# A change to a kernel

A Trainium2 kernel in raw Bass. Each change is traced through the code before it is run; then its result is given, and at the end why.

## The inputs

From the reference program:

~~~python
kernel_name = 'mk_perceiver_d1_seqx_r4_670a15'
~~~

The reference program's inputs, by name, type and shape:

~~~text
x: float32 [4, 256, 256]
ctx_1024: float32 [4, 4096, 256]
L0_xattn_w1_w: float32 [256, 256]
L0_xattn_w1_b: float32 [256]
L0_xattn_w2_w: float32 [256, 512]
L0_xattn_w2_b: float32 [256]
L0_attn_q_w: float32 [256, 256]
L0_attn_q_b: float32 [256]
L0_attn_k_w: float32 [256, 256]
L0_attn_k_b: float32 [256]
L0_attn_v_w: float32 [256, 256]
L0_attn_v_b: float32 [256]
L0_attn_o_w: float32 [256, 256]
L0_attn_o_b: float32 [256]
L0_ffn_gate_w: float32 [8, 256]
L0_ffn_wg: float32 [8, 1024, 256]
L0_ffn_wu: float32 [8, 1024, 256]
L0_ffn_wd: float32 [8, 256, 1024]
~~~

## The kernel

This version passes the check below. Parts that the changes do not touch are left out, as marked.

~~~python
import concourse.bass as bass
from concourse import mybir
from contextlib import ExitStack
F32 = mybir.dt.float32
F32R = mybir.dt.float32r
I32 = mybir.dt.int32
ALU = mybir.AluOpType
ACT = mybir.ActivationFunctionType
X_AXIS = mybir.AxisListType.X
P = 128
BATCH, NTOK, D = 4, 256, 256
KEYS = 4096
TOK = BATCH * NTOK
TILES = TOK // P
TPB = NTOK // P
DUOS = TILES // 2
DC = D // P
KT = KEYS // P
BANK = 512
TPG = BANK // P
CHUNKS = KEYS // BANK
PIECES = KEYS // BANK
PAIR = 2
PAIRS = KT // PAIR
HEADS, DH, WIN = 16, 16, 64
HPC = P // DH
SEEN = [P, P + WIN]
KEY0 = [0, P - WIN]
UNITS = [(t, hc) for t in range(2) for hc in range(DC)]
GROUPS = [HPC * (t + 1) // 4 for t, _ in UNITS]
GROUP0 = [sum(GROUPS[:u]) for u in range(len(UNITS))]
E, INNER, TOPK = 8, 1024, 2
IC = INNER // P
MAT = D * INNER // P
NMAT = 3
MATGROUPS = MAT // BANK
SLOT_TILES = (TOK * TOPK + E * (P - 1)) // P
SLOTS = SLOT_TILES * P
ROW = D + 2
RESULTS = TOK * TOPK
WARM = 8
EPS = 1e-5
LOWEST = -3.0e38
MASKED = -1.0e30
FIRST = 1
EPB = E // BATCH
PPB = EPB * NMAT
GPB = PPB * MATGROUPS
BESIDE = 2
WAITING = BESIDE * CHUNKS // MATGROUPS
GPB_ACT = GPB - MATGROUPS
def perceiver(nc, x, ctx, w1_w, w1_b, w2_w, w2_b, q_w, q_b, k_w, k_b, v_w, v_b, o_w, o_b,
              gate_w, wg, wu, wd, out):
    stack = ExitStack()
    with stack:
        def sb(name, cols, dt=F32):
            return stack.enter_context(nc.sbuf_tensor(name, [P, cols], dt))
        def sem(name):
            return stack.enter_context(nc.semaphore(name))
        wt_dram = nc.dram_tensor("turned_weights", [E, P, NMAT * MAT], F32).ap()
        xg_dram = nc.dram_tensor("rows_by_expert", [SLOTS, ROW], F32).ap()
        y_dram = nc.dram_tensor("results_by_token", [RESULTS + P, D], F32).ap()
# ... lines 63 to 65 left out
        def cut(region, widths):
            at, parts = 0, []
            for w in widths:
                parts.append(region[:, at:at + w])
                at += w
            assert at <= region.shape[1], (at, region.shape)
            return parts
# ... lines 73 to 82 left out
        qT, kT, x2nT = [r.rearrange("p (c n) -> p c n", c=DC) for r in (qT_f, kT_f, x2nT_f)]
        v_tok = v_f.rearrange("p (t d) -> p t d", t=TILES)
# ... lines 85 to 107 left out
        def two_parts(name, cols):
            return [stack.enter_context(nc.sbuf_tensor(f"{name}_{part}", [P, cols], F32R)) for part in ("high", "low")]
# ... lines 110 to 120 left out
        vwT = sb("vwT", DC * D)[:, :].rearrange("p (c n) -> p c n", c=DC)
# ... lines 122 to 128 left out
        earlier = sb("earlier", P)
# ... lines 130 to 134 left out
        vbr = sb("vb_rows", D)
# ... lines 136 to 169 left out
        before = sb("chosen_before", TILES * E)[:, :].rearrange("p (t e) -> p t e", t=TILES)
# ... lines 171 to 179 left out
        psum = stack.enter_context(nc.psum_tensor("psum", [P, 8 * BANK], F32))
        bank = [psum[:, n * BANK:(n + 1) * BANK] for n in range(8)]
# ... lines 182 to 190 left out
        dve_step = sem("dve_step")
        var_ready, sd_ready, xn_ready = sem("var_ready"), sem("sd_ready"), sem("xn_ready")
        setup_done, setup_act, setup_dve = sem("setup_done"), sem("setup_act"), sem("setup_dve")
# ... lines 194 to 201 left out
        w_turned, w_out, waiting_out = sem("w_turned"), sem("w_out"), sem("waiting_out")
        oT_ready = sem("oT_ready")
        fused_done, x1_ready = sem("fused_done"), sem("x1_ready")
        p2_done, proj_done, p2_act, p2_dve = sem("p2_done"), sem("proj_done"), sem("p2_act"), sem("p2_dve")
        zeroed = sem("zeroed")
        q_ready, v_ready = sem("q_ready"), sem("v_ready")
        local_done, row_max, bias_ready, local_exp = sem("local_done"), sem("row_max"), sem("bias_ready"), sem("local_exp")
# ... lines 209 to 245 left out
        N_CONST = 12
# ... lines 247 to 256 left out
            def load_ctx(b, n, quarters):
                src = ctx[bass.ds(b, 1)].rearrange("a (p t) d -> p (a t) d", p=P)
                for q in quarters:
                    t = slice(q * KT // 4, (q + 1) * KT // 4)
                    sp.dma_start(ctx_sb[n][:, t, :], src[:, t, :]).then_inc(ctx_loaded[n][q], 16)
            def load_piece(b, k):
                e = b * EPB + k // NMAT
                m = k % NMAT
                if m < 2:
                    src = (wg, wu)[m][bass.ds(e, 1)].rearrange("a (c p) n -> p (a c) n", p=P)
                    dst = w_nat[k % 2].rearrange("p (c n) -> p c n", c=IC)
                else:
                    src = wd[bass.ds(e, 1)].rearrange("a (c p) n -> p (a c) n", p=P)
                    dst = w_nat[k % 2].rearrange("p (c n) -> p c n", c=DC)
                sp.dma_start(dst, src).then_inc(w_loaded[k % 2], 16)
            def store_piece(b, k):
                e = b * EPB + k // NMAT
                m = k % NMAT
                if k == WAITING:
                    sp.wait_ge(waiting_out, b * MATGROUPS + MATGROUPS)
                else:
                    sp.wait_ge(w_out, b * GPB_ACT + (k + 1 - (k > WAITING)) * MATGROUPS + FIRST)
                sp.dma_start(wt_dram[bass.ds(e, 1), :, m * MAT:(m + 1) * MAT].rearrange("a p n -> p (a n)"),
                             w_turn[k % 2]).then_inc(w_stored[k % 2], 16)
# ... lines 281 to 305 left out
            def expert_rows(j):
                e = sp.value_load(owner[0:1, bass.ds(j, 1)], min_val=0, max_val=E - 1)
                return wt_dram[bass.ds(e, 1), :, :].rearrange("a p n -> p (a n)")
            def load_rows(j, n, waits):
                if waits:
                    sp.wait_ge(xgT_ready, j - 1)
                sp.dma_start(xg[n], xg_dram[bass.ds(j * P, P), :]).then_inc(xg_loaded[n], 16)
            def load_up(j, n, waits):
                rows = expert_rows(j)
                if waits:
                    sp.wait_ge(low_ready, (j - 1) * 4)
                sp.dma_start(w_up[n], rows[:, 0:2 * MAT]).then_inc(up_loaded[n], 16)
            def load_down(j, n, waits):
                rows = expert_rows(j)
                if waits:
                    sp.wait_ge(y_done, j - 1)
                sp.dma_start(w_down[n], rows[:, 2 * MAT:3 * MAT]).then_inc(down_loaded[n], 16)
# ... lines 323 to 356 left out
        def _(pool):
# ... lines 358 to 412 left out
            for n in range(2):
                pool.wait_ge(w_stored[n], 16 * E * NMAT // 2 + FIRST)
            nc.gpsimd.memset(v_own_f, 0.0).then_inc(zeroed, 1)
            for hc in range(DC):
                nc.gpsimd.memset(local[DC + hc][:, :, 0:KEY0[1]], 0.0).then_inc(zeroed, 1)
            pool.dma_start(xg_dram.rearrange("(t p) d -> p t d", p=P),
                           no_row[:, :].rearrange("p (a d) -> p a d", a=1).broadcast_to([P, SLOT_TILES, ROW])).then_inc(zero_stored, 16)
            pool.wait_ge(p2_act, 4 + DC)
            def local_queries(b, u):
                t, hc = UNITS[u]
                src = qT[:, hc, bass.ds(b * NTOK + t * P, P)].rearrange("p (a n) -> p a n", a=1).broadcast_to([P, HPC, P])
                own = head_rows[:, :].rearrange("p (h a) -> p h a", a=1).broadcast_to([P, HPC, P])
                nc.gpsimd.tensor_tensor(q_own[u % 2], src, own, ALU.mult).then_inc(q_ready, 1)
            def local_norm(b, u):
                t = UNITS[u][0]
                pool.wait_ge(inv_ready, b * len(UNITS) + u + 1)
                part = local[u][:, :, KEY0[t]:KEY0[t] + SEEN[t]]
                nc.gpsimd.tensor_tensor(part, part, hinv[:, u, :].rearrange("p (h a) -> p h a", a=1).broadcast_to([P, HPC, SEEN[t]]),
                                        ALU.mult).then_inc(normed, 1)
            def local_batch(b, more):
                for u in range(len(UNITS)):
                    if u < 3 or more:
                        local_norm(b if u < 3 else b + 1, (u + 1) % 4)
                    if u < 1 or more:
                        pool.wait_ge(local_done, b * len(UNITS) + u + 2 + FIRST)
                        local_queries(b if u < 1 else b + 1, (u + 3) % 4)
            local_queries(0, 0)
# ... lines 440 to 442 left out
            local_queries(0, 2)
            pool.wait_ge(p2_act, 4 + 3 * DC)
            with pool.Fori(0, BATCH - 1) as b:
                local_batch(b, True)
            local_batch(BATCH - 1, False)
            pool.wait_ge(localpv_done, BATCH * len(UNITS) + FIRST)
            for n in range(TOPK):
                nc.gpsimd.iota(rows[n][:, :, D + 1], pattern=[[P * TOPK, TILES]], base=n, channel_multiplier=TOPK,
# ... lines 451 to 460 left out
            def store_results(j, n, before):
                pool.wait_ge(y_ready, j + 1)
                if before is not None:
                    pool.wait_ge(y_stored[1 - n], before)
                if j is not 0:
                    pool.wait_ge(paused, j)
                nc.gpsimd.tensor_tensor(pool_pause[:, 0:1], zeros[:, 0:1], zeros[:, 0:1], ALU.add).then_inc(paused, 1)
                pool.indirect_dma_start(
                    out=y_dram, out_offset=bass.IndirectOffsetOnAxis(ap=target[n][:, :], axis=0),
                    in_=yt[n], in_offset=None).then_inc(y_stored[n], 16)
# ... lines 471 to 477 left out
        def _(act):
            def deviation(k, s):
                two = slice(2 * s, 2 * s + 2)
                act.wait_ge(var_ready, k * DUOS + s + 1)
                nc.scalar.activation(sd[:, two], mv[:, two, 1], ACT.Sqrt, bias=eps_c[:, :]).then_inc(sd_ready, 1)
            def turned_norm(k, dst, banks, done, at, out):
                deviation(k, 0)
                for s in range(DUOS):
                    if s + 1 < DUOS:
                        deviation(k, s + 1)
                    act.wait_ge(done, at + s)
                    copy(dst[:, :, 2 * s * P:(2 * s + 2) * P], bank[banks[s]].rearrange("p (c n) -> p c n", c=DC)).then_inc(out, 1)
            def copy(dst, src):
                return nc.scalar.activation(dst, src, ACT.Copy)
# ... lines 492 to 509 left out
            with act.Fori(0, BATCH // 2) as i:
                for n in range(2):
                    b = i * 2 + n
                    def expert_out(g):
                        k = g // MATGROUPS
                        if g % MATGROUPS == 0:
                            act.wait_ge(w_stored[k % 2], b * (16 * PPB // 2) + 16 * (k // 2) + FIRST)
                        act.wait_ge(w_turned, b * GPB + g + 1 + FIRST)
                        copy(w_turn[k % 2][:, (g % MATGROUPS) * BANK:(g % MATGROUPS + 1) * BANK], bank[4 + g % 2]).then_inc(w_out, 1)
                    def ctx_out(ch):
                        for c in range(DC):
                            act.wait_ge(ctx_turned, b * (CHUNKS * DC) + (ch * DC + c + 1))
                            if c == 0 and ch < 2:
                                act.wait_ge(pv_done, b * PAIRS + FIRST)
                            elif c == 0:
                                act.wait_ge(scores_done, b * (CHUNKS * TPB) + (ch - 1) * TPB + FIRST)
                            copy(ctxT_hi[:, ch % 2, c, :], bank[c]).then_inc(ctxT_high, 1)
                    def probs(k):
                        for t in range(TPB):
                            part = scores[t][:, k * (KEYS // PIECES):(k + 1) * (KEYS // PIECES)]
                            nc.scalar.activation(part, part, ACT.Exp, bias=nmax[:, t:t + 1],
                                                 accum_out=lpart[:, t, k:k + 1]).then_inc(exp_done, 1)
                    def values_high(g):
                        if g >= 4:
                            act.wait_ge(pv_done, b * PAIRS + g - 3 + FIRST)
                        copy(val_hi[:, g % 4], ctx_sb[n][:, g * PAIR:(g + 1) * PAIR, :]).then_inc(val_high[1], 1)
                    ctx_out(0)
                    for ch in range(CHUNKS):
                        if ch + 1 < CHUNKS:
                            ctx_out(ch + 1)
                        for g in range(BESIDE * ch, BESIDE * (ch + 1)):
                            expert_out(g)
                    act.wait_ge(max_ready, b * TPB + TPB)
                    act.wait_ge(x1_ready, b + FIRST)
                    probs(0)
                    values_high(1)
                    probs(1)
                    for g in range(PAIRS):
                        act.wait_ge(probs_turned, b * PAIRS + g + 1 + FIRST)
                        act.wait_ge(pv_done, b * PAIRS + max(g - 1, 0) + FIRST)
                        copy(pT_hi[:, g % 2], bank[g % 2].rearrange("p (k n) -> p k n", k=PAIR)).then_inc(probsT_high, 1)
                        if g % 2 == 0 and g // 2 + 2 < PIECES:
                            probs(g // 2 + 2)
                        elif g % 2 == 1 and g + 2 < PAIRS:
                            values_high(g + 2)
                    for g in range(BESIDE * CHUNKS + MATGROUPS, GPB):
                        expert_out(g)
            turned_norm(1, x2nT, range(DUOS), p2_done, 1, p2_act)
            act.wait_ge(biases_loaded, 16 * len(biases))
            for s in range(4 * DC):
                act.wait_ge(proj_done, s + 1)
                half, (dst, bias), c = s // (2 * DC), ((qT, qbc), (kT, kbc))[s // DC % 2], s % DC
                nc.scalar.activation(dst[:, c, half * BANK:(half + 1) * BANK], bank[(4 + s) % 8], ACT.Identity,
                                     bias=bias[:, c:c + 1]).then_inc(p2_act, 1)
            def local_softmax(b, u):
                t = UNITS[u][0]
                act.wait_ge(bias_ready, b * len(UNITS) + u + 1)
                for h in range(HPC):
                    part = local[u][:, h, KEY0[t]:KEY0[t] + SEEN[t]]
                    last = nc.scalar.activation(part, part, ACT.Exp, bias=hbias[:, u, h:h + 1], scale=float(DH) ** -0.5,
                                                accum_out=hsum[:, u, h:h + 1])
                last.then_inc(local_exp, 1)
            def local_batch(b, more):
                for u in range(len(UNITS)):
                    if u < 2 or more:
                        local_softmax(b if u < 2 else b + 1, (u + 2) % 4)
# ... lines 576 to 587 left out
            def group_of(n, g):
                return w_up[n].rearrange("p (m c n) -> p m c n", m=2, c=DC)[:, g // 2, :, g % 2 * BANK:(g % 2 + 1) * BANK]
            def high(n, g):
                copy(w_hi[:, g % 3], group_of(n, g)).then_inc(high_ready, 1)
            def tile_step(j, n, first=False, last=False):
# ... lines 593 to 601 left out
                if not last:
                    act.wait_ge(up_loaded[1 - n], (j + 1 + n) * 8 + 8 if n else (j + 2) * 8)
                    act.wait_ge(u_done, j * 2 + 2)
                    for g in range(3):
                        high(1 - n, g)
            def tile_hidT(j, n):
                for half in range(2):
                    act.wait_ge(hid_turned, j * 2 + half + 1)
                    copy(hidT[n][:, half * BANK:(half + 1) * BANK], bank[4 + half]).then_inc(hidT_ready, 1)
# ... lines 611 to 621 left out
        def _(dve):
            step = [0]
            def then(ins):
                step[0] += 1
                ins.then_inc(dve_step, 1)
                dve.wait_ge(dve_step, step[0])
            def statistics(k, s):
                two = range(2 * s, 2 * s + 2)
                for t in two:
                    last = nc.vector.bn_stats(bn[:, t, :], xr[:, t, :])
                then(last)
                for t in two:
                    last = nc.vector.bn_aggr(mv[:, t, :], bn[:, t, :])
                last.then_inc(var_ready, 1)
            def normalise(k, s, dst):
                two = slice(2 * s, 2 * s + 2)
                dve.wait_ge(sd_ready, k * DUOS + s + 1)
                then(nc.vector.reciprocal(rstd[:, two], sd[:, two]))
                for t in range(2 * s, 2 * s + 2):
                    nc.vector.tensor_scalar(dst[:, t, :], xr[:, t, :], mv[:, t, 0:1], rstd[:, t:t + 1],
                                            ALU.subtract, ALU.mult).then_inc(xn_ready, 1)
            def layer_norm(k, dst, before):
                for s in range(DUOS):
                    before(s)
                    statistics(k, s)
                    if s > 0:
                        normalise(k, s - 1, dst)
                normalise(k, DUOS - 1, dst)
            layer_norm(0, xn, lambda s: dve.wait_ge(x_loaded[s], 16))
            for s in range(4):
# ... lines 652 to 656 left out
                nc.vector.tensor_tensor(part, part, b2r[:, :].rearrange("p (a d) -> p a d", a=1).broadcast_to([P, 2, D]),
                                        ALU.add).then_inc(setup_dve, 1)
            step_at = step[0]
            PER = 2
            with dve.Fori(0, BATCH // 2) as i:
                for n in range(2):
                    b = i * 2 + n
                    def then_b(ins, k):
                        ins.then_inc(dve_step, 1)
                        dve.wait_ge(dve_step, b * PER + (step_at + k))
                    def ctx_low(ch):
                        for c in range(DC):
                            dve.wait_ge(ctxT_high, b * (CHUNKS * DC) + (ch * DC + c + 1))
                            nc.vector.tensor_tensor(ctxT_lo[:, ch % 2, c, :], bank[c], ctxT_hi[:, ch % 2, c, :].bitcast(F32),
                                                    ALU.subtract).then_inc(ctxT_ready, 1)
# ... lines 672 to 688 left out
                    def waiting_piece(g):
                        if g == 0:
                            dve.wait_ge(w_stored[WAITING % 2], b * (16 * PPB // 2) + 16 * (WAITING // 2) + FIRST)
                        at = WAITING * MATGROUPS + g
                        dve.wait_ge(w_turned, b * GPB + at + 1 + FIRST)
                        nc.vector.tensor_copy(w_turn[WAITING % 2][:, g * BANK:(g + 1) * BANK], bank[4 + at % 2]).then_inc(waiting_out, 1)
                    def values_low(g):
                        dve.wait_ge(val_high[g % 2], b * (PAIRS // 2) + g // 2 + 1)
                        nc.vector.tensor_tensor(val_lo[:, g % 4], ctx_sb[n][:, g * PAIR:(g + 1) * PAIR, :], val_hi[:, g % 4].bitcast(F32),
                                                ALU.subtract).then_inc(val_ready, 1)
                    def probs_low(g):
                        dve.wait_ge(probsT_high, b * PAIRS + g + 1)
                        nc.vector.tensor_tensor(pT_lo[:, g % 2], bank[g % 2].rearrange("p (k n) -> p k n", k=PAIR), pT_hi[:, g % 2].bitcast(F32),
                                                ALU.subtract).then_inc(probsT_ready, 1)
# ... lines 703 to 712 left out
                    dve.wait_ge(exp_done, b * (TPB * PIECES) + TPB * PIECES)
                    then_b(nc.vector.tensor_reduce(lsum[:, :], lpart, axis=X_AXIS, op=ALU.add), 1)
                    then_b(nc.vector.reciprocal(linv[:, :], lsum[:, :]), 2)
                    dve.wait_ge(pv_done, b * PAIRS + PAIRS + FIRST)
# ... lines 717 to 720 left out
                    for t in range(TPB):
                        part = xr[:, bass.ds(b * TPB + t, 1), :].rearrange("p a d -> p (a d)")
                        last = nc.vector.scalar_tensor_tensor(out=part, in0=bank[6][:, t * D:(t + 1) * D], scalar=linv[:, t:t + 1], in1=part,
                                                              op0=ALU.mult, op1=ALU.add)
                    last.then_inc(x1_ready, 1)
            step[0] += BATCH * PER
            dve.wait_ge(x1_ready, BATCH + FIRST)
            dve.wait_ge(probs_turned, BATCH * PAIRS + FIRST)
            layer_norm(1, x2n, lambda s: None)
            dve.wait_ge(xn_ready, 2 * TILES)
            dve.wait_ge(biases_loaded, 16 * len(biases))
            then(nc.vector.tensor_tensor(xr, xr, obr[:, :].rearrange("p (a d) -> p a d", a=1).broadcast_to([P, TILES, D]), ALU.add))
            for s in range(4):
                dve.wait_ge(proj_done, 4 * DC + s + 1)
                nc.vector.tensor_tensor(v_tok[:, 2 * s:2 * s + 2, :], bank[(4 + 4 * DC + s) % 8].rearrange("p (t d) -> p t d", t=2),
                                        vbr[:, :].rearrange("p (a d) -> p a d", a=1).broadcast_to([P, 2, D]),
                                        ALU.add).then_inc(p2_dve, 1)
            dve.wait_ge(p2_dve, 4)
            dve.wait_ge(zeroed, 1 + DC)
            def local_values(b):
                dve.wait_ge(localpv_done, b * len(UNITS) + FIRST)
                for t in range(TPB):
                    dst = v_own[:, t].rearrange("p c (h n) -> p (c h) n", h=HPC)[:, :, 0:DH]
                    last = nc.vector.tensor_copy(dst, v_tok[:, bass.ds(b * TPB + t, 1), :].rearrange("p a (h n) -> p (a h) n", n=DH))
                last.then_inc(v_ready, 1)
            def local_max(b, u):
                t = UNITS[u][0]
                dve.wait_ge(local_done, b * len(UNITS) + u + 1 + FIRST)
                wide = P if t == 0 else NTOK
                nc.vector.memset(pause[:, 0:1], 0.0)
                for h in range(HPC):
                    at = (u * HPC * P if t == 0 else 0) + h * wide
                    last = nc.vector.tensor_tensor_reduce(
                        out=local[u][:, h, KEY0[t]:KEY0[t] + SEEN[t]], in0=psum[:, at:at + SEEN[t]], in1=mask[t][:, :],
                        scale=1.0, scalar=LOWEST, op0=ALU.add, op1=ALU.max, accum_out=hmax[:, u, h:h + 1])
                last.then_inc(row_max, 1)
                dve.wait_ge(row_max, b * len(UNITS) + u + 1 + FIRST)
                nc.vector.tensor_scalar(hbias[:, u, :], hmax[:, u, :], -float(DH) ** -0.5, None, ALU.mult).then_inc(bias_ready, 1)
            def local_inv(b, u):
                dve.wait_ge(local_exp, b * len(UNITS) + u + 1)
                nc.vector.reciprocal(hinv[:, u, :], hsum[:, u, :]).then_inc(inv_ready, 1)
            def local_evict(b, u, groups):
                for g in groups:
                    at = GROUP0[u] + g
                    dve.wait_ge(local_turned, b * sum(GROUPS) + at + 1 + FIRST)
                    nc.vector.tensor_copy(pT[:, at % 4], bank[4 + at % 2].rearrange("p (k n) -> p k n", k=TPG)).then_inc(localT_ready, 1)
            def local_out(b, u):
                t, hc = UNITS[u]
                dve.wait_ge(localpv_done, b * len(UNITS) + u + 1 + FIRST)
                nc.vector.tensor_copy(headsT[:, hc, bass.ds(b * NTOK + t * P, P)], bank[6 + u % 2][:, 0:P]).then_inc(heads_ready, 1)
            def local_batch(b, more):
                for u in range(len(UNITS)):
                    local_evict(b, u, range(2))
                    if u < 3 or more:
                        local_inv(b if u < 3 else b + 1, (u + 1) % 4)
                    if u < 2 or more:
                        local_max(b if u < 2 else b + 1, (u + 2) % 4)
                    local_evict(b, u, range(2, GROUPS[u]))
                    local_out(b, u)
                if more:
                    local_values(b + 1)
            local_values(0)
            local_max(0, 0)
            local_max(0, 1)
            local_inv(0, 0)
            with dve.Fori(0, BATCH - 1) as b:
                local_batch(b, True)
            local_batch(BATCH - 1, False)
            def output(s):
                dve.wait_ge(p2c_done, s + 1)
                part = xr[:, 2 * s:2 * s + 2, :]
                then(nc.vector.tensor_tensor(part, part, bank[s].rearrange("p (t d) -> p t d", t=2), ALU.add))
            layer_norm(2, x3n, output)
            dve.wait_ge(p3_done, 5)
            then(nc.vector.tensor_copy(lo, bank[4][:, 0:TILES * E].rearrange("p (t e) -> p t e", t=TILES)))
            def over_e(col):
                return col.rearrange("p (t a) -> p t a", a=1).broadcast_to([P, TILES, E])
            then(nc.vector.tensor_reduce(lmax[:, :], lo, axis=X_AXIS, op=ALU.max))
            nc.vector.tensor_tensor(ex, lo, over_e(lmax[:, :]), ALU.subtract).then_inc(lm_ready, 1)
            other = lo.rearrange("p t (a f) -> p t a f", a=1).broadcast_to([P, TILES, E, E])
            own = lo.rearrange("p t (e a) -> p t e a", a=1).broadcast_to([P, TILES, E, E])
            nc.vector.tensor_tensor(above, other, own, ALU.is_gt)
            then(nc.vector.tensor_tensor(ties, other, own, ALU.is_equal))
            flat = "p t e f -> p t (e f)"
            low = lower_i.rearrange("p e f -> p (e f)").rearrange("p (a n) -> p a n", a=1).broadcast_to([P, TILES, E * E])
            then(nc.vector.tensor_tensor(ties.rearrange(flat), ties.rearrange(flat), low, ALU.mult))
            then(nc.vector.tensor_tensor(above.rearrange(flat), above.rearrange(flat), ties.rearrange(flat), ALU.add))
            then(nc.vector.tensor_reduce(place, above, axis=X_AXIS, op=ALU.add))
            nc.vector.tensor_scalar(chosen, place, float(TOPK) - 0.5, None, ALU.is_lt).then_inc(chosen_ready, 1)
# ... lines 810 to 813 left out
            nc.vector.tensor_reduce(before, above, axis=X_AXIS, op=ALU.add)
            nc.vector.tensor_reduce(csum[:, :], chosen.rearrange("p t e -> p e t"), axis=X_AXIS, op=ALU.add).then_inc(sums_ready, 1)
            for n in range(TOPK):
                nc.vector.tensor_scalar(nth[n], place, float(n), None, ALU.is_equal)
# ... lines 818 to 846 left out
            def tile_xgT(j, n):
                dve.wait_ge(xg_turned, j + 1)
                nc.vector.tensor_copy(way[n][:, :], xg[n][:, D:ROW])
                nc.vector.tensor_copy(xgT_hi[:, n], bank[7][:, 0:DC * P]).then_inc(xgT_high, 1)
                dve.wait_ge(xgT_high, j + 1)
                nc.vector.tensor_tensor(xgT_lo[:, n], bank[7][:, 0:DC * P], xgT_hi[:, n].bitcast(F32), ALU.subtract).then_inc(xgT_ready, 1)
            def low(n, g, count):
                dve.wait_ge(high_ready, count)
                whole = w_up[n].rearrange("p (m c n) -> p m c n", m=2, c=DC)[:, g // 2, :, g % 2 * BANK:(g % 2 + 1) * BANK]
                nc.vector.tensor_tensor(w_lo[:, g % 3], whole, w_hi[:, g % 3].bitcast(F32), ALU.subtract).then_inc(low_ready, 1)
            def tile_hid(j, n):
                for half in range(2):
                    dve.wait_ge(silu_ready, j * 2 + half + 1)
                    dve.wait_ge(u_done, j * 2 + half + 1)
                    cols = slice(half * BANK, (half + 1) * BANK)
                    last = nc.vector.tensor_tensor(hid[n][:, cols], silu[n][:, cols], bank[2 + half], ALU.mult)
                last.then_inc(hid_ready, 1)
            def tile_way(j, n, again):
                if again is not None:
                    dve.wait_ge(y_stored[n], again)
                nc.vector.tensor_copy(weight[n][:, :], way[n][:, 0:1])
                return nc.vector.tensor_copy(target[n][:, :], way[n][:, 1:2])
            def tile_y(j, n):
                dve.wait_ge(y_done, j + 1)
                nc.vector.tensor_scalar(yt[n], bank[6][:, 0:D], weight[n][:, 0:1], None, ALU.mult).then_inc(y_ready, 1)
            def tile_step(j, n, fresh=False, last=False):
                if j is not 0:
                    tile_way(j - 1, 1 - n, None if fresh else (j - 2 + n) * 8)
                low(n, 3, j * 4 + 4)
                tile_hid(j, n)
                if not last:
                    tile_xgT(j + 1, 1 - n)
                    for g in range(3):
                        low(1 - n, g, (j + 1) * 4 + g + 1)
                if j is not 0:
                    tile_y(j - 1, 1 - n)
# ... lines 883 to 894 left out
            for t in range(TILES):
                dve.wait_ge(y_loaded[t], 16)
                then(nc.vector.tensor_tensor(x3n[:, t, :], y_of[:, t, 0, :], y_of[:, t, 1, :], ALU.add))
                nc.vector.tensor_tensor(x3n[:, t, :], x3n[:, t, :], xr[:, t, :], ALU.add).then_inc(out_ready, 1)
        @block.tensor
        def _(pe):
            def turn(dst, src):
                return nc.tensor.transpose(dst, src, ident[0:src.shape[0], 0:src.shape[0]])
            def turn_two(k, s, src, dst):
                pe.wait_ge(xn_ready, k * TILES + 2 * s + 2)
                for c in range(DC):
                    for t in range(2):
                        last = turn(dst[:, (c * 2 + t) * P:(c * 2 + t + 1) * P], src[:, 2 * s + t, c * P:(c + 1) * P])
                return last
# ... lines 909 to 912 left out
            def turn_weight(nat, width, f0, s):
                w = nat.rearrange("p (c n) -> p c n", c=DC)
                for f in range(2):
                    for o in range(DC):
                        last = turn(bank[s][:, (f * DC + o) * P:(f * DC + o + 1) * P], w[:, o, (f0 + f) * P:(f0 + f + 1) * P])
                return last
# ... lines 919 to 924 left out
            for s in range(4):
                kc, half = s // 2, s % 2
                for c in range(DC):
                    last = nc.tensor.matmul(bank[(2, 7, 0, 1)[s]], w1T[:, c, kc * P:(kc + 1) * P], xnT[:, c, half * BANK:(half + 1) * BANK],
                                            start=c == 0, stop=c == DC - 1)
                last.then_inc(setup_done, 1)
            for s in range(4):
                for t in range(2):
                    for c in range(DC):
                        last = nc.tensor.matmul(bank[3 + s][:, t * D:(t + 1) * D], xnT[:, c, (2 * s + t) * P:(2 * s + t + 1) * P],
                                                w2T[:, c, :], start=c == 0, stop=c == DC - 1)
                last.then_inc(setup_done, 1)
            pe.wait_ge(small_loaded, 16 * 4)
            pe.wait_ge(setup_act, 9)
            for s, nat in enumerate((q_nat, k_nat, v_nat, o_nat)):
                if s >= 2:
                    pe.wait_ge(setup_dve, s - 1)
                turn_weight(nat, D, 0, (2, 7, 3, 4)[s]).then_inc(setup_done, 1)
            pe.wait_ge(setup_act, 15)
            with pe.Fori(0, BATCH // 2) as i:
                for n in range(2):
                    b = i * 2 + n
                    def turn_ctx(ch):
                        if ch % 2 == 0:
                            pe.wait_ge(ctx_loaded[n][ch // 2], i * 16 + 16)
                        for c in range(DC):
                            if ch == 0:
                                pe.wait_ge(probsT_ready, b * PAIRS + FIRST)
                            else:
                                pe.wait_ge(ctxT_ready, b * (CHUNKS * DC) + (ch - 1) * DC + c + 1)
                            for k in range(TPG):
                                last = turn(bank[c][:, k * P:(k + 1) * P], ctx_sb[n][:, ch * TPG + k, c * P:(c + 1) * P])
                            last.then_inc(ctx_turned, 1)
                    def score(ch):
                        if ch == 0:
                            pe.wait_ge(queries_ready, b + 1)
                        pe.wait_ge(ctxT_ready, b * (CHUNKS * DC) + (ch + 1) * DC)
                        for t in range(TPB):
                            pe.wait_ge(scores_out, b * (TPB * CHUNKS) + max(ch - 1, 0) * TPB + (t + 1 if ch else 0) + FIRST)
                            for c in range(DC):
                                for m, (q, k) in enumerate(((bf_lo, ctxT_hi), (bf_hi, ctxT_lo), (bf_hi, ctxT_hi))):
                                    last = nc.tensor.matmul(bank[2 + t], q[:, n, c, t * P:(t + 1) * P], k[:, ch % 2, c, :],
                                                            start=c == 0 and m == 0, stop=c == DC - 1 and m == 2)
                            last.then_inc(scores_done, 1)
                    def turn_expert(g):
                        k, gq = g // MATGROUPS, g % MATGROUPS
                        if gq == 0:
                            pe.wait_ge(w_loaded[k % 2], b * (16 * PPB // 2) + 16 * (k // 2 + 1))
                        if 0 <= g - 2 - WAITING * MATGROUPS < MATGROUPS:
                            pe.wait_ge(waiting_out, b * MATGROUPS + g - 1 - WAITING * MATGROUPS)
                        else:
                            pe.wait_ge(w_out, b * GPB_ACT + max(g - 1 - (MATGROUPS if g > WAITING * MATGROUPS + 2 else 0), 0) + FIRST)
                        for q in range(TPG):
                            if k % NMAT < 2:
                                src = w_nat[k % 2].rearrange("p (c n) -> p c n", c=IC)[:, TPG * (gq % 2) + q, (gq // 2) * P:(gq // 2 + 1) * P]
                            else:
                                ic = 2 * gq + q // 2
                                src = w_nat[k % 2].rearrange("p (c n) -> p c n", c=DC)[:, q % 2, ic * P:(ic + 1) * P]
                            last = turn(bank[4 + g % 2][:, q * P:(q + 1) * P], src)
                        last.then_inc(w_turned, 1)
                    turn_ctx(0)
                    for ch in range(CHUNKS):
                        if ch + 1 < CHUNKS:
                            turn_ctx(ch + 1)
                        score(ch)
                        for g in range(BESIDE * ch, BESIDE * (ch + 1)):
                            turn_expert(g)
                    for g in range(WAITING * MATGROUPS, (WAITING + 1) * MATGROUPS):
                        turn_expert(g)
                    def turn_probs(g):
                        if g % 2 == 0:
                            pe.wait_ge(exp_done, b * (TPB * PIECES) + (g // 2 + 1) * TPB)
                        if g < 2:
                            pe.wait_ge(ctxT_ready, b * (CHUNKS * DC) + CHUNKS * DC)
                        else:
                            pe.wait_ge(probsT_ready, b * PAIRS + g - 1 + FIRST)
                        for k in range(PAIR):
                            for t in range(TPB):
                                at = k * NTOK + t * P
                                last = turn(bank[g % 2][:, at:at + P], scores[t][:, (g * PAIR + k) * P:(g * PAIR + k + 1) * P])
                        last.then_inc(probs_turned, 1)
                    def weigh(g):
                        pe.wait_ge(val_ready, b * PAIRS + g + 1)
                        pe.wait_ge(probsT_ready, b * PAIRS + g + 1 + FIRST)
                        if g == 0:
                            pe.wait_ge(x1_ready, b + FIRST)
                        for k in range(PAIR):
                            for c in range(DC):
                                for m, (v, p) in enumerate(((val_lo, pT_hi), (val_hi, pT_lo), (val_hi, pT_hi))):
                                    last = nc.tensor.matmul(bank[6 + c][:, 0:NTOK], v[:, g % 4, k, c * P:(c + 1) * P], p[:, g % 2, k, :],
                                                            start=g == 0 and k == 0 and m == 0,
                                                            stop=g == PAIRS - 1 and k == PAIR - 1 and m == 2)
                        last.then_inc(pv_done, 1)
# ... lines 1018 to 1025 left out
                    for t in range(TPB):
                        for c in range(DC):
                            last = nc.tensor.matmul(bank[6][:, t * D:(t + 1) * D], oT[:, c, t * P:(t + 1) * P], w2T[:, DC + c, :],
                                                    start=c == 0, stop=c == DC - 1)
                    last.then_inc(fused_done, 1)
            pe.wait_ge(x1_ready, BATCH + FIRST)
            pe.wait_ge(w_out, BATCH * GPB_ACT + FIRST)
            def project(s):
                half, w, hc = s // (2 * DC), (qwT, kwT)[s // DC % 2], s % DC
                if s >= 4:
                    pe.wait_ge(p2_act, s - 3)
                for c in range(DC):
                    last = nc.tensor.matmul(bank[(4 + s) % 8], w[:, c, hc * P:(hc + 1) * P], x2nT[:, c, half * BANK:(half + 1) * BANK],
                                            start=c == 0, stop=c == DC - 1)
                last.then_inc(proj_done, 1)
            for s in range(DUOS):
                turn_two(1, s, x2n, bank[s]).then_inc(p2_done, 1)
                if s >= 1:
                    pe.wait_ge(p2_act, 2)
                    project(s - 1)
            pe.wait_ge(p2_act, 4)
            for s in range(DUOS - 1, 4 * DC):
                project(s)
            for s in range(4):
                at = 4 + 4 * DC + s
                pe.wait_ge(p2_act, at - 7)
                for t in range(2):
                    for c in range(DC):
                        last = nc.tensor.matmul(bank[at % 8][:, t * D:(t + 1) * D], x2nT[:, c, (2 * s + t) * P:(2 * s + t + 1) * P],
                                                vwT[:, c, :], start=c == 0, stop=c == DC - 1)
                last.then_inc(proj_done, 1)
            pe.wait_ge(p2_act, 4 + 4 * DC)
            pe.wait_ge(p2_dve, 4)
            pe.wait_ge(zeroed, 1 + DC)
            def local_score(b, u):
                t, hc = UNITS[u]
                pe.wait_ge(q_ready, b * len(UNITS) + u + 1)
                pe.wait_ge(row_max, b * len(UNITS) + u + FIRST)
                for h in range(HPC):
                    at = u * HPC * P + h * P if t == 0 else h * NTOK
                    last = nc.tensor.matmul(psum[:, at:at + SEEN[t]], q_own[u % 2][:, h, :],
                                            kT[:, hc, bass.ds(b * NTOK + KEY0[t], SEEN[t])], start=True, stop=True)
                last.then_inc(local_done, 1)
            def local_turn(b, u, g):
                tiles = UNITS[u][0] + 1
                at = GROUP0[u] + g
                pe.wait_ge(localT_ready, b * sum(GROUPS) + max(at - 1, 0) + FIRST)
                for k in range(TPG):
                    h, kt = (g * TPG + k) // tiles, k % tiles
                    last = turn(bank[4 + at % 2][:, k * P:(k + 1) * P], local[u][:, h, kt * P:(kt + 1) * P])
                last.then_inc(local_turned, 1)
            def local_weigh(b, u):
                t, hc = UNITS[u]
                tiles = t + 1
                if u == 0:
                    pe.wait_ge(v_ready, b + 1)
                pe.wait_ge(heads_ready, b * len(UNITS) + max(u - 1, 0) + FIRST)
                for g in range(GROUPS[u]):
                    pe.wait_ge(localT_ready, b * sum(GROUPS) + GROUP0[u] + g + 1 + FIRST)
                    for k in range(TPG):
                        h, kt = (g * TPG + k) // tiles, k % tiles
                        last = nc.tensor.matmul(bank[6 + u % 2][:, 0:P], v_own[:, kt, hc, h * P:(h + 1) * P], pT[:, (GROUP0[u] + g) % 4, k, :],
                                                start=g == 0 and k == 0, stop=g == GROUPS[u] - 1 and k == TPG - 1)
                    if g + 2 < GROUPS[u]:
                        local_turn(b, u, g + 2)
                last.then_inc(localpv_done, 1)
            def local_batch(b, more):
                for u in range(len(UNITS)):
                    pe.wait_ge(normed, b * len(UNITS) + u + 1)
                    local_turn(b, u, 0)
                    local_turn(b, u, 1)
                    if u < 2 or more:
                        local_score(b if u < 2 else b + 1, (u + 2) % 4)
                    local_weigh(b, u)
            local_score(0, 0)
            local_score(0, 1)
            with pe.Fori(0, BATCH - 1) as b:
                local_batch(b, True)
            local_batch(BATCH - 1, False)
            pe.wait_ge(heads_ready, BATCH * len(UNITS) + FIRST)
            for s in range(4):
                for t in range(2):
                    for c in range(DC):
                        last = nc.tensor.matmul(bank[s][:, t * D:(t + 1) * D], headsT[:, c, (2 * s + t) * P:(2 * s + t + 1) * P],
                                                owT[:, c, :], start=c == 0, stop=c == DC - 1)
                last.then_inc(p2c_done, 1)
            def logits(s):
                pe.wait_ge(p3_act, s + 1)
                for t in range(2 * s, 2 * s + 2):
                    for c in range(DC):
                        last = nc.tensor.matmul(bank[4][:, t * E:(t + 1) * E], x3nT[:, c, t * P:(t + 1) * P], gwT[:, c, :],
                                                start=c == 0, stop=c == DC - 1)
                return last
# ... lines 1119 to 1126 left out
            pe.wait_ge(sums_ready, 1)
            nc.tensor.matmul(bank[6][:, 0:E], ones[:, :], csum[:, :], start=True, stop=True).then_inc(counts_done, 1)
            nc.tensor.matmul(bank[5][:, 0:TILES * E], ones[:, :], before.rearrange("p t e -> p (t e)"), start=False, stop=True).then_inc(ranks_done, 1)
            pe.wait_ge(slots_ready, 1)
            def tile_turn(j, n, arrived):
                pe.wait_ge(xg_loaded[n], arrived)
                if j is not 0:
                    pe.wait_ge(xgT_ready, j)
                for c in range(DC):
                    last = turn(bank[7][:, c * P:(c + 1) * P], xg[n][:, c * P:(c + 1) * P])
                last.then_inc(xg_turned, 1)
            def turn_hid(j, n):
                pe.wait_ge(hid_ready, j + 1)
                if j is not 0:
                    pe.wait_ge(hidT_ready, j * 2)
                for half in range(2):
                    for k in range(TPG):
                        at = (half * TPG + k) * P
                        last = turn(bank[4 + half][:, k * P:(k + 1) * P], hid[n][:, at:at + P])
                    last.then_inc(hid_turned, 1)
# ... lines 1147 to 1164 left out
            def tile_down(j, n, arrived):
                pe.wait_ge(down_loaded[n], arrived)
                if j is not 0:
                    pe.wait_ge(y_ready, j)
                for ic in range(IC):
                    if ic % TPG == 0:
                        pe.wait_ge(hidT_ready, j * 2 + ic // TPG + 1)
                    at = ic * D
                    last = nc.tensor.matmul(bank[6][:, 0:D], hidT[n][:, ic * P:(ic + 1) * P], w_down[n][:, at:at + D],
                                            start=ic == 0, stop=ic == IC - 1)
                last.then_inc(y_done, 1)
# ... lines 1176 to 1181 left out
            def two_tiles(j2, more):
                tile_up(j2, 1)
                tile_turn(j2 + 1, 0, (j2 + 3) * 8)
                tile_down(j2 - 1, 0, (j2 + 1) * 8)
                tile_up(j2 + 1, 0)
                if more:
                    tile_turn(j2 + 2, 1, (j2 + 3) * 8)
                tile_down(j2, 1, (j2 + 1) * 8)
# ... lines 1190 to 1194 left out
_INS = ["x", "ctx_1024", "L0_xattn_w1_w", "L0_xattn_w1_b", "L0_xattn_w2_w", "L0_xattn_w2_b", "L0_attn_q_w", "L0_attn_q_b",
        "L0_attn_k_w", "L0_attn_k_b", "L0_attn_v_w", "L0_attn_v_b", "L0_attn_o_w", "L0_attn_o_b", "L0_ffn_gate_w",
        "L0_ffn_wg", "L0_ffn_wu", "L0_ffn_wd"]
def kernel(**inputs):
# ... lines 1199 to 1203 left out
    for name in _INS:
        a = np.ascontiguousarray(inputs[name])
        arrays[name + "_dram"] = a
        args.append(nc.dram_tensor(name + "_dram", a.shape, mybir.dt.from_np(a.dtype), kind="ExternalInput").ap())
    out = nc.dram_tensor("out_dram", (BATCH, NTOK, D), F32, kind="ExternalOutput").ap()
# ... lines 1209 to 1212 left out
~~~

## The check

Each version is built for the chip and then run in the instruction-level simulator with its race detector on. The run must end, and the outputs must be finite and agree with the reference within bounds. A version can fail by a data race, a semaphore race, a deadlock, NaN or inf, wrong values, a read of memory that it has not written, or a refusal by the build. The simulator fills memory that was never written with NaN and refuses most reads of bytes that still belong to an earlier tile. The race detector takes semaphore waits and drains, with what follows from them, as order. Queue order serves between TensorE's matmuls and transposes, except in the row-tile case below; on another engine it does not order a compute instruction's write after an earlier compute instruction's read, whatever the distance. It also counts as data races, when nothing orders them, two engines on one PSUM bank and 32-partition quadrant, reads included; two matmuls from different row tiles of one tiling mode into one bank and quadrant; and two Pool instructions in which different Q7 cores both read or both write the same 16 partitions, the cores being counted from each operand's start partition. A wait on an engine's compute instruction covers its earlier compute instructions. Most reads of SBUF or PSUM bytes last written under another tensor's name are refused, padding included.

## Change 1, to the kernel above

~~~diff
--- before.py
+++ after.py
@@ -535,10 +535,10 @@
                         copy(val_hi[:, g % 4], ctx_sb[n][:, g * PAIR:(g + 1) * PAIR, :]).then_inc(val_high[1], 1)
                     ctx_out(0)
                     for ch in range(CHUNKS):
+                        for g in range(BESIDE * ch, BESIDE * (ch + 1)):
+                            expert_out(g)
                         if ch + 1 < CHUNKS:
                             ctx_out(ch + 1)
-                        for g in range(BESIDE * ch, BESIDE * (ch + 1)):
-                            expert_out(g)
                     act.wait_ge(max_ready, b * TPB + TPB)
                     act.wait_ge(x1_ready, b + FIRST)
                     probs(0)
@@ -730,13 +730,6 @@
             dve.wait_ge(xn_ready, 2 * TILES)
             dve.wait_ge(biases_loaded, 16 * len(biases))
             then(nc.vector.tensor_tensor(xr, xr, obr[:, :].rearrange("p (a d) -> p a d", a=1).broadcast_to([P, TILES, D]), ALU.add))
-            for s in range(4):
-                dve.wait_ge(proj_done, 4 * DC + s + 1)
-                nc.vector.tensor_tensor(v_tok[:, 2 * s:2 * s + 2, :], bank[(4 + 4 * DC + s) % 8].rearrange("p (t d) -> p t d", t=2),
-                                        vbr[:, :].rearrange("p (a d) -> p a d", a=1).broadcast_to([P, 2, D]),
-                                        ALU.add).then_inc(p2_dve, 1)
-            dve.wait_ge(p2_dve, 4)
-            dve.wait_ge(zeroed, 1 + DC)
             def local_values(b):
                 dve.wait_ge(localpv_done, b * len(UNITS) + FIRST)
                 for t in range(TPB):
@@ -779,10 +772,17 @@
                     local_out(b, u)
                 if more:
                     local_values(b + 1)
-            local_values(0)
             local_max(0, 0)
             local_max(0, 1)
             local_inv(0, 0)
+            for s in range(4):
+                dve.wait_ge(proj_done, 4 * DC + s + 1)
+                nc.vector.tensor_tensor(v_tok[:, 2 * s:2 * s + 2, :], bank[(4 + 4 * DC + s) % 8].rearrange("p (t d) -> p t d", t=2),
+                                        vbr[:, :].rearrange("p (a d) -> p a d", a=1).broadcast_to([P, 2, D]),
+                                        ALU.add).then_inc(p2_dve, 1)
+            dve.wait_ge(p2_dve, 4)
+            dve.wait_ge(zeroed, 1 + DC)
+            local_values(0)
             with dve.Fori(0, BATCH - 1) as b:
                 local_batch(b, True)
             local_batch(BATCH - 1, False)
@@ -941,6 +941,7 @@
                     pe.wait_ge(setup_dve, s - 1)
                 turn_weight(nat, D, 0, (2, 7, 3, 4)[s]).then_inc(setup_done, 1)
             pe.wait_ge(setup_act, 15)
+            pe.wait_ge(setup_dve, 4)
             with pe.Fori(0, BATCH // 2) as i:
                 for n in range(2):
                     b = i * 2 + n
@@ -984,11 +985,11 @@
                         last.then_inc(w_turned, 1)
                     turn_ctx(0)
                     for ch in range(CHUNKS):
+                        for g in range(BESIDE * ch, BESIDE * (ch + 1)):
+                            turn_expert(g)
                         if ch + 1 < CHUNKS:
                             turn_ctx(ch + 1)
                         score(ch)
-                        for g in range(BESIDE * ch, BESIDE * (ch + 1)):
-                            turn_expert(g)
                     for g in range(WAITING * MATGROUPS, (WAITING + 1) * MATGROUPS):
                         turn_expert(g)
                     def turn_probs(g):
@@ -1046,21 +1047,11 @@
             pe.wait_ge(p2_act, 4)
             for s in range(DUOS - 1, 4 * DC):
                 project(s)
-            for s in range(4):
-                at = 4 + 4 * DC + s
-                pe.wait_ge(p2_act, at - 7)
-                for t in range(2):
-                    for c in range(DC):
-                        last = nc.tensor.matmul(bank[at % 8][:, t * D:(t + 1) * D], x2nT[:, c, (2 * s + t) * P:(2 * s + t + 1) * P],
-                                                vwT[:, c, :], start=c == 0, stop=c == DC - 1)
-                last.then_inc(proj_done, 1)
             pe.wait_ge(p2_act, 4 + 4 * DC)
-            pe.wait_ge(p2_dve, 4)
-            pe.wait_ge(zeroed, 1 + DC)
             def local_score(b, u):
                 t, hc = UNITS[u]
                 pe.wait_ge(q_ready, b * len(UNITS) + u + 1)
-                pe.wait_ge(row_max, b * len(UNITS) + u + FIRST)
+                pe.wait_ge(row_max, b * len(UNITS) + (0 if u == 1 else u) + FIRST)
                 for h in range(HPC):
                     at = u * HPC * P + h * P if t == 0 else h * NTOK
                     last = nc.tensor.matmul(psum[:, at:at + SEEN[t]], q_own[u % 2][:, h, :],
@@ -1099,6 +1090,16 @@
                     local_weigh(b, u)
             local_score(0, 0)
             local_score(0, 1)
+            for s in range(4):
+                at = 4 + 4 * DC + s
+                pe.wait_ge(p2_act, at - 7)
+                for t in range(2):
+                    for c in range(DC):
+                        last = nc.tensor.matmul(bank[at % 8][:, t * D:(t + 1) * D], x2nT[:, c, (2 * s + t) * P:(2 * s + t + 1) * P],
+                                                vwT[:, c, :], start=c == 0, stop=c == DC - 1)
+                last.then_inc(proj_done, 1)
+            pe.wait_ge(p2_dve, 4)
+            pe.wait_ge(zeroed, 1 + DC)
             with pe.Fori(0, BATCH - 1) as b:
                 local_batch(b, True)
             local_batch(BATCH - 1, False)
~~~

### Trace

1. The hunks in order.
 - ACT batch loop: `expert_out` of chunk `ch` now precedes `ctx_out(ch + 1)`. Touches banks 0, 1, 4, 5, `w_turn`, `w_out`, `ctxT_high`.
 - DVE: four `v_tok` evictions, the `p2_dve` and `zeroed` waits and `local_values(0)` move behind `local_max(0, 0)`, `local_max(0, 1)`, `local_inv(0, 0)`.
 - PE setup: adds `pe.wait_ge(setup_dve, 4)`.
 - PE batch loop: `turn_expert` precedes `turn_ctx(ch + 1)` and `score(ch)`.
 - PE: V projections (banks 4..7) and the two waits move behind two `local_score` calls.
 - `row_max` threshold for u=1 drops by one.

2. Can the first experts hit live setup data? PE now runs turn_ctx(0), then expert 0 into bank 4 and expert 1 into bank 5, ahead of score(0). Setup matmuls filled banks 3, 4, 5, 6. `pe.wait_ge(setup_dve, s - 1)` before reusing banks 3 and 4 implies one increment per s, so bank 5 is free at 3; the added 4 covers it. Four increments come from the printed DVE loop before its batch loop, so the wait is reachable. Bank 4 then holds the turned `o_nat`; its eviction is not printed, but `pe.wait_ge(setup_act, 15)` stands at the end of setup. Counting 4 norm, 3 weight, 4 query and 4 weight evictions gives 15, which fits.

3. Does the new interleave deadlock? PE: c0, e0, e1, c1, s0, e2, e3, c2, s1. ACT: c0, e0, e1, c1, e2, e3, c2. PE e2 needs `w_out` at 1+FIRST, which is ACT e0; of PE's work, ACT e0 waits for PE e0. ACT c2 needs `scores_done` at 2+FIRST, which is s0, before PE e2. Middle, ch=4: PE e8 needs ACT e6, issued before ACT c4; ACT e8 waits for piece 0 stored, which needs w_out through e3. Last, ch=7: e14 and e15, then score(7), then 16..19 for DVE. No cycle appears. DVE's loop order and SP's order are left out; neither is guessed at.

4. Start of batch 1: does expert 0 overwrite bank 4 or 5 unread? Its wait is 1*20 + 0 + FIRST, all 20 ACT evictions of batch 0, including g=22 and 23. Closed by `b * GPB_ACT + max(...)`. The ctxT_hi slots keep their scores_done and pv_done waits, and the relative order of ctx and score on PE is unchanged.

5. Relaxed `row_max`. Unit 0 writes columns 0..1023 (banks 0, 1), unit 1 writes 1024..2047 (banks 2, 3). For b=0, u=1 waits 1, the FIRST value, while DVE may read banks 0 and 1: different banks. For b=1, u=1 waits 5, meaning units 0..3 of batch 0 were read, including unit 3 over banks 0..3. Unit 2 still waits b*4+3, hence units 0 and 1 read. q_own[1] is a different slot from q_own[0].

6. PSUM under the moved V projections. project(4..7) used banks 0..3, and local_score(0, 0) still follows `pe.wait_ge(p2_act, 4 + 4 * DC)`, which is 12. V projections use (12..15)%8 = 4..7, whose earlier contents were evicted at p2_act 5..8, the values of `at - 7`. local_turn into bank 4 follows `pe.wait_ge(p2_dve, 4)`.

7. Does DVE wait on something behind itself? local_max(0, 0) needs local_done 2 from PE, which now scores before projecting V. local_inv(0, 0) needs ACT's exp, which needs bias_ready 1 from DVE, already issued. Then proj_done 9..12 arrives from PE without needing DVE. Pool feeds q_ready from p2_act 6; the few lines before its unit 2 are left out, but need no V result on the printed side.

8. Lost `zeroed` ordering for the first two maxima? They write local[0] and local[1]; the zeroed strips are in local[2] and local[3], first maximised inside local_batch after the wait. Pool's w_stored waits and memsets precede its q_ready increment, so q_ready, PE, local_done carry that order to DVE anyway. local_values(0) still follows p2_dve 4 and zeroed 3, so v_tok is complete and v_own is zeroed. local_weigh waits `v_ready`.

9. Could local[0] or local[1] share bytes with x2nT or vwT, now read later than local_max writes? vwT has its own tensor. The cut giving x2nT and local is left out. The printed lines show no overlap; this remains the residual risk.

10. No fault follows from the printed lines. The riskiest new access is expert 1's write to bank 5 ahead of score(0), closed by `pe.wait_ge(setup_dve, 4)`; next is u=1 scoring beside DVE's reads, separated by banks. The forecast is a pass.

Verdict before the run: it passes the check (chance of passing: 82 in 100).

### Result

The version passed the check.

## Why change 1 passed

A near version failed with a data race:

~~~text
PsumBankConflict: PSUM bank conflict (core 0): PE WRITE(psum) and the earlier DVE READ(psum) both use PSUM bank 5, partitions 0-31, and nothing orders them: the earlier instruction is DVE instruction #33 and engine PE is only synchronized with DVE instructions through #32.
Prior Instruction I-1718 : DVE TensorTensor wait:S[setup_done]>=14 out=[dt.float32@residual_set+1024:[[2048, 128], [1, 512]]] in=[dt.float32@residual_set+1024:[[2048, 128], [1, 512]], dt.float32@psum_set+2560:[[4096, 128], [1, 512]]] op=AluOpType.add  update:S[dve_step]++1
[cut]
~~~

From that version to this one:

~~~diff
--- before.py
+++ after.py
@@ -942,4 +942,5 @@
                 turn_weight(nat, D, 0, (2, 7, 3, 4)[s]).then_inc(setup_done, 1)
             pe.wait_ge(setup_act, 15)
+            pe.wait_ge(setup_dve, 4)
             with pe.Fori(0, BATCH // 2) as i:
                 for n in range(2):
~~~

The place most easily broken is the batch loop's entry. `turn_expert(1)` writes `bank[4 + g % 2]`, bank 5, and now precedes `score(0)`. Setup left the third residual product in `bank[3 + s]`, also bank 5 at s=2, which DVE still has to read.

Before the added line, PE's last wait on `setup_dve` is `s - 1` at s=3, which is 2. That covers only the reads of banks 3 and 4. The near version lacks `pe.wait_ge(setup_dve, 4)`. Its message names DVE's read at psum offset 2560 = 5 × 512, into residual offset 1024 = 2 × 512, hence s=2, with PE synchronised only through the DVE instruction before it. The PE writer's text is cut; it is likely expert 1's transpose. A count of 3 would release bank 5; 4 also covers bank 6.

The original order needed no such line: `score(0)` waited on `ctxT_ready`, incremented by DVE after its setup reads, before any expert transpose.

The deciding rule comes from the checker and the message: two engines on one bank and quadrant need an order. The PSUM page supports it. The relaxed `row_max` wait holds because units 0 and 1 use banks 0, 1 and 2, 3. The message prints `dve_step` because the named read of PSUM is not the printed addition of `b2r`, which takes no PSUM operand and increments `setup_dve`: it must stand in the left-out lines just before that addition, and its `dve_step` increment matches the helper `then`. The `setup_dve` increment of the same s comes after it and so covers it.

The trace in hindsight. Step 2 decided it: bank 5 is free at `setup_dve` 3, PE had waited only for 2, and the added 4 covers it. The recount agrees: 20 `w_out` increments per batch, `row_max` 5 for unit 1 of batch 1, V projections in banks 4 to 7 after `p2_act` 5 to 8. Step 2's sum of 15 `setup_act` increments rests on left-out lines. So do the DVE and SP loop order in step 3, Pool's lines before unit 2 in step 7, and the overlap of `local` with x2nT in step 9. The pass settles these doubts for the simulator; it says nothing about the chip.

To carry over. When PE work moves ahead of a step whose wait also ordered earlier PSUM reads by another engine, list each bank the moved work writes first and check that a remaining wait covers the last reader of that bank.
